# A change to a kernel

A Trainium2 kernel in raw Bass. Each change is traced through the code before it is run; then its result is given, and at the end why.

## The inputs

From the reference program:

~~~python
kernel_name = 'mk_lm_tower_d1_tok_ids256_r4_009238'
~~~

The reference program's inputs, by name, type and shape:

~~~text
x: int32 [8, 512]
L0_tok_base_embeddings: float32 [8000, 64]
L0_tok_rule_transform: float32 [100, 64, 64]
L0_tok_token_rules: int32 [8000]
L0_attn_Q: float32 [8, 32, 64]
L0_attn_K: float32 [8, 32, 64]
L0_attn_VO: float32 [8, 64, 64]
L0_ffn_Wg: float32 [64, 8]
L0_ffn_bg: float32 [8]
L0_ffn_bias: float32 [8]
L0_ffn_W1: float32 [8, 64, 128]
L0_ffn_b1: float32 [8, 128]
L0_ffn_W2: float32 [8, 128, 64]
L0_ffn_b2: float32 [8, 64]
~~~

## The kernel

This version passes the check below. Parts that the changes do not touch are left out, as marked.

~~~python
# ... lines 1 to 4 stand in the diff
COPIES = 8
def shape_constants():
    p = np.arange(128)
    eye = np.eye(128)
    before = (p[:, None] < p[None, :]).astype(np.float64)
    ramp = np.broadcast_to(p[None, :], (128, 128))
    cols = np.stack([p, p + 128], axis=1)
    c = np.arange(8)
    earlier = np.broadcast_to((c[None, :] < c[:, None]).reshape(1, 64), (128, 64))
    copy = (p % COPIES)[:, None]
    return np.concatenate([eye, before, ramp, cols, earlier, copy], axis=1).astype(np.float32)
def packed_weights(Q, K, VO, Wg, bg, gbias, W1, b1, W2, b2):
    H, R, D = Q.shape
    NE, _, HID = W1.shape
# ... lines 19 to 24 left out
    for hh in range(2):
# ... lines 26 to 32 left out
def lm_tower_kernel(nc, ids_in, table, rules, weights, consts, out, dims):
    F32, F32R, BF16, I32 = mybir.dt.float32, mybir.dt.float32r, mybir.dt.bfloat16, mybir.dt.int32
    ALU, ACT, AX = mybir.AluOpType, mybir.ActivationFunctionType, mybir.AxisListType
    B, T, VOCAB, D, NR, H, R, NE, HID = dims
    ROW = table.shape[1]
    J = T // 128
    NC = B * J
    QC = 8
    NQ = NC // QC
# ... lines 42 to 50 stand in the diff
    NPAIR = H // 2
    EPS = 1e-5
    SC = 1.0 / float(D) ** 0.5
    NSTAY = 2 * NPAIR * D + NPAIR * D + NE * D + NE + NE // 2 + 3 * NE
    NLOAD = 4 * 128 + NE * HID
    LEAD = 12
    ctx = ExitStack()
    with ctx:
        def sb(name, shape, dt=F32):
            return ctx.enter_context(nc.sbuf_tensor(name, shape, dt))
# ... lines 61 to 68 stand in the diff
        copy_f = cst[:, 386 + QC * QC:387 + QC * QC]
        earlier = cst[:, 386:386 + QC * QC].rearrange("p (c k) -> p c k", k=QC)
        before = sb("before", [128, 128], BF16)
        ones_bf = sb("ones_bf", [128, 128], BF16)
        stay = sb("stay", [128, NSTAY])
        at = 0
        parts = []
# ... lines 76 to 78 left out
        vo_blk = parts[0].rearrange("p (q t e) -> p q t e", q=NPAIR, t=2)
        vo_row0 = parts[1].rearrange("p (q e) -> p q e", q=NPAIR)
        w2_f = parts[2].rearrange("p (e d) -> p e d", e=NE)
        b1_f, b2_f, wg_f = parts[3], parts[4], parts[5]
# ... lines 83 to 89 stand in the diff
        wg_l = sb("wg_l", [128, NE], F32R)
# ... lines 91 to 98 stand in the diff
        qk_h = sb("qk_h", [128, 4, 512], F32R)
        qk_l = sb("qk_l", [128, 4, 512], F32R)
        mx = sb("mx", [128, 2, 4 * J])
        negm = sb("negm", [4 * J, 2, 128], F32R)
# ... lines 103 to 109 stand in the diff
        gt = sb("gt", [128, 8, J, NE])
# ... lines 111 to 150 stand in the diff
            out_done dve_chain pool_chain""".split()
        S = {n: sem(n) for n in names}
        e_got = [sem(f"e_got{q}") for q in range(NQ)]
        e_in_sem = [sem(f"e_in{i}") for i in range(NE_IN // 2)]
        y_loaded = [sem(f"y_loaded{b}") for b in range(B)]
        y_out_sem = [sem(f"y_out{i}") for i in range(4)]
        RING = 2
        XT, PROJ, MT, RT, VO_STEPS = 4, (5, 6, 7, 8), (13, 5), 6, (9, 11, 13, 14)
        XT2, GATE, UP, DOWN, BACK = 7, 8, (9, 10, 11, 12, 13, 14, 15, 15), (12, 15, 15), (1, 2, 3, 4)
        def last_products(k):
            def down(b):
# ... lines 162 to 168 left out
            return {0: [("down", B - 3, 3), ("xT2", B - 2, 0)],
# ... lines 170 to 176 left out
                    8: down(B - 2) + back(B - 2, (0, 1)),
                    9: back(B - 2, (2, 3)),
# ... lines 179 to 184 stand in the diff
                return last_products(k)
            if k == 0 and 0 <= b - 3 < B:
                todo.append(("down", b - 3, 3))
            if k == MT[1] and 0 <= b < B:
# ... lines 189 to 199 stand in the diff
                todo.append(("rt", b - 1, 0))
# ... lines 201 to 204 left out
            if k in VO_STEPS and 0 <= b - 1 < B:
                todo.append(("vo", b - 1, VO_STEPS.index(k)))
# ... lines 207 to 212 stand in the diff
        def ring(a):
            return bank[6 + slot[a] % RING]
        def drained(eng, a):
            n = slot[a] - RING
# ... lines 217 to 222 stand in the diff
                eng.wait_ge(S["rsum_ready"], b + 1)
            if kind == "vo":
                eng.wait_ge(S["vo_used"], J * b + i + 1)
# ... lines 226 to 241 left out
        def folded(eng, a):
            if term[a] >= 2:
                kind, b, i = sums[term[a] - 2]
                eng.wait_ge(S["h1_ready" if kind == "vo" else "h2_ready"], J * b + i + 1)
        def s_units(b, k):
            nb, kk = divmod(16 * b + k + LEAD, 16)
# ... lines 248 to 275 stand in the diff
                             ones_r[0:32, :].bitcast(F32)).then_inc(S["ks_one"], 16)
            def stack(b, g):
                if g == 0:
                    sp.wait_ge(S["qk_lo"], 4 * b + 4)
# ... lines 280 to 287 left out
            def max_row(b, half):
                sp.wait_ge(S["negm_ready"], 2 * b + half + 1)
                sp.dma_start(qs[96:97, b % 2, 4 * half:4 * half + 4, :].rearrange("o h (t n) -> o (h t) n", n=128).bitcast(F32),
                             negm[:, half, :].bitcast(F32)).then_inc(S["m_in"], 16)
                sp.wait_ge(S["m_in"], 32 * b + 16 * half + 16)
            for b in range(-2, B + 1):
                if 0 <= b - 1 < B:
# ... lines 295 to 297 left out
                    for hh in range(2):
                        sp.dma_start(srow[4 * hh:4 * hh + 4, :], ctxT[64 * hh:64 * hh + 1, (b - 1) % 2, :, :]).then_inc(S["srow_in"], 16)
                    sp.wait_ge(S["srow_in"], 32 * b)
                if 0 <= b + 1 < B:
# ... lines 302 to 311 stand in the diff
                for done in range(B - 3, B) if b == B else range(b - 3, b - 2) if b >= 3 else ():
                    sp.wait_ge(S["h2_ready"], J * (done + 1))
                    sp.dma_start(out[done].rearrange("(p j) d -> p j d", j=J),
                                 hbuf[:, done * J:(done + 1) * J, :]).then_inc(S["out_done"], 16)
            sp.wait_ge(S["out_done"], 16 * B)
# ... lines 317 to 341 stand in the diff
                _, b, i = a_
# ... lines 343 to 347 left out
                at = 0
                while width >= D:
# ... lines 350 to 353 left out
                    at += width
# ... lines 355 to 364 stand in the diff
                            fold(a, "vo_used", "h1_ready")
                        if a[0] == "back":
                            fold(a, "bk_used", "h2_ready")
# ... lines 368 to 383 stand in the diff
                for r in range(2):
                    ins = nc.scalar.copy(eT[0:D, g % 2, r * 256:(r + 1) * 256], bank[g % 2][64 * r:64 * r + 64, 0:256])
                ins.then_inc(S["eT_ok"], 1)
            for b in range(-2, B + 1):
                for k in range(16):
# ... lines 389 to 402 left out
                    if k % 4 == 3 and 0 <= b < B:
# ... lines 404 to 407 left out
                            act.wait_ge(S["srow_in"], 32 * (b - 1))
# ... lines 409 to 414 stand in the diff
                                act.wait_ge(S["proj_ps"], 4 * ab)
                            nc.scalar.copy(xs[:, 0, :], ring(a)[:]).then_inc(S["x_hi"], 1)
# ... lines 417 to 441 left out
                    if (b, k) in gate_exps:
                        act.wait_ge(S["gd_ready"], gate_exps.index((b, k)) + 1)
                        nc.scalar.activation(gs[:, 5, :], gs[:, 4, :], ACT.Exp).then_inc(S["ge_ready"], 1)
# ... lines 445 to 455 stand in the diff
                link(V.tensor_scalar(f, f, 0.0, float(size - 1), ALU.max, ALU.min))
# ... lines 457 to 462 left out
            V.tensor_scalar(ids[:, 1, :], f, idf[:, 1, 0:1], None, ALU.add).then_inc(S["ids_ok"], 1)
            V.memset(zrow[:], 0.0).then_inc(S["zero_set"], 1)
            V.tensor_copy(before[:], before_f).then_inc(S["cons_ok"], 1)
            V.memset(ones_bf[:], 1.0).then_inc(S["cons_ok"], 1)
            V.memset(ones_f[:], 1.0).then_inc(S["cons_ok"], 1)
# ... lines 468 to 509 stand in the diff
                link(V.tensor_scalar(ahead, both, (B * T).bit_length() - 1, None, ALU.logical_shift_right))
                link(V.tensor_scalar(at_in, both, TS - 1, 2, ALU.bitwise_and, ALU.logical_shift_left))
                link(V.tensor_tensor(past, nth, ahead, ALU.add))
                link(V.scalar_tensor_tensor(gap, past, float(NR - 1), rule_i[:, c0:c1], ALU.add, ALU.subtract))
# ... lines 514 to 535 stand in the diff
                else:
                    dve.wait_ge(S["h1_ready"], J * (b + 1))
                h4 = hbuf[:, b * J:(b + 1) * J, :]
                wide = [128, J, D]
                s_ = [ln_s[:, i, :] for i in range(8)]
                link(V.tensor_reduce(s_[0], h4, AX.X, ALU.add))
                link(V.tensor_scalar(s_[1], s_[0], 1.0 / D, None, ALU.mult))
                yield
                link(V.tensor_tensor(ln_c[:], h4, s_[1].unsqueeze(2).to_broadcast(wide), ALU.subtract))
                yield
                link(V.tensor_tensor(ln_q[:], ln_c[:], ln_c[:], ALU.mult))
                yield
                link(V.tensor_reduce(s_[2], ln_q[:], AX.X, ALU.add))
                link(V.tensor_scalar(s_[3], s_[2], 1.0 / D, EPS, ALU.mult, ALU.add))
                link(V.tensor_scalar(s_[4].bitcast(I32), s_[3].bitcast(I32), 1, None, ALU.logical_shift_right))
                yield
                link(V.tensor_scalar(s_[5].bitcast(I32), s_[4].bitcast(I32), -1.0, float(0x5F3759DF), ALU.mult, ALU.add))
                for i in range(3):
                    if i == 1:
                        yield
                    link(V.scalar_tensor_tensor(s_[6], s_[5], -0.5, s_[5], ALU.mult, ALU.mult))
# ... lines 557 to 563 stand in the diff
                l, eq, cand, oh1, l2, oh2, t1, t2 = (gt[:, i, :, :] for i in range(8))
# ... lines 565 to 592 left out
                link(V.tensor_tensor(t1, oh1, over_e(w1_), ALU.mult))
# ... lines 594 to 615 stand in the diff
                        n = 32 * nb + u
# ... lines 617 to 620 left out
                    for a in aux_at(b, k):
                        kind, ab, i = a
# ... lines 623 to 625 left out
                            V.tensor_tensor(lo_rows, ring(a)[64:128, :], lo_rows.bitcast(F32), ALU.subtract).then_inc(S["xs_ready"], 1)
# ... lines 627 to 647 left out
                        if kind == "vo":
# ... lines 649 to 652 left out
                            V.tensor_tensor(vtmp[:, term[a] % 2, :].rearrange("p (q t e) -> p t q e", t=2, e=D),
                                            ring(a)[:].rearrange("p (q t e) -> p t q e", t=2, e=D),
                                            rsum[:, i, :, :].unsqueeze(3).to_broadcast([128, 2, NPAIR, D]),
                                            ALU.mult).then_inc(S["vo_used"], 1)
        @block.tensor
# ... lines 658 to 705 stand in the diff
                out_ = ring(a)
                if kind == "xT":
                    pe.wait_ge(S["xn_ready"], b + 1)
# ... lines 709 to 718 stand in the diff
                    M(out_[:], wqk_h[:, i, :], xs[:, 0, :], start=True, stop=False)
                    M(out_[:], wqk_l[:, i, :], xs[:, 0, :], start=False, stop=True).then_inc(S["proj_ps"], 1)
                if kind == "gate":
                    pe.wait_ge(S["xs2_ready"], b + 1)
                    for j in range(J):
                        o = out_[:, j * NE:(j + 1) * NE]
                        M(o, xs[:, 1, j * 128:(j + 1) * 128], wg_h[:], start=True, stop=False)
                        last = M(o, xs[:, 1, j * 128:(j + 1) * 128], wg_l[:], start=False, stop=True)
# ... lines 727 to 754 left out
            for b in range(-2, B + 1):
                for k in range(16):
# ... lines 757 to 779 left out
                    if 0 <= b < B:
                        pair, ut = k // 4, k % 4
                        pe.wait_ge(S["exp_done"], 32 * b + 2 * k + 2)
                        pe.wait_ge(S["xa_ready"], b + 1)
# ... lines 784 to 790 stand in the diff
                    for a in aux_at(b, k):
# ... lines 792 to 802 left out
    table = np.zeros((COPIES, vocab, width + 4), np.float32)
    table[:, :, 0:width] = emb
    table[:, :, width] = kinds.astype(np.int32).view(np.float32)
    table = table.reshape(COPIES * vocab, -1)
# ... lines 807 to 814 left out
    heads, rank = weights[0].shape[0:2]
    experts, _, hidden = weights[5 + 1].shape
    lm_tower_kernel(nc, *args, out, (batch, seq, vocab, width, rules.shape[0], heads, rank, experts, hidden))
    return run_bass_kernel_spmd(nc, [arrays], core_ids=[0]).results[0]["out"]
~~~

## The check

Each version is built for the chip and then run in the instruction-level simulator with its race detector on. The run must end, and the outputs must be finite and agree with the reference within bounds. A version can fail by a data race, a semaphore race, a deadlock, NaN or inf, wrong values, a read of memory that it has not written, or a refusal by the build. The simulator fills memory that was never written with NaN and refuses most reads of bytes that still belong to an earlier tile.

## Change 1, to the kernel above

~~~diff
--- before.py
+++ after.py
@@ -1,4 +1,5 @@
 from contextlib import ExitStack
+from itertools import chain
 import numpy as np
 import concourse.bass as bass
 from concourse import mybir
@@ -42,9 +43,15 @@
     TS = 64
     SHIFT = 6
     GT = 512 // TS
-    MAXT = NR + (B * T - 1) // TS
-    NG = -(-MAXT // GT)
-    NGP = -(-NG // 2)
+    FIRST = 2 * J
+    SPAN = ((0, FIRST), (FIRST, NC))
+    NG = [-(-(NR + ((hi - lo) * 128 - 1) // TS) // GT) for lo, hi in SPAN]
+    BASE = (0, NG[0])
+    TOTAL = NG[0] + NG[1]
+    PAIRS = [[g] if g + 1 == end else [g, g + 1] for base, n in zip(BASE, NG) for end in (base + n,)
+             for g in range(base, base + n, 2)]
+    NP0 = -(-NG[0] // 2)
+    XNR, XAR = 2, 3
     NE_IN = 8
     AHEAD = 3
     WARM = 10
@@ -61,8 +68,8 @@
         def sem(name):
             return ctx.enter_context(nc.semaphore(name))
         bank = [ctx.enter_context(nc.psum_tensor(f"bank{i}", [128, 512], F32)) for i in range(8)]
-        emb_sorted = nc.dram_tensor("emb_sorted", (NG * 512, D), F32, kind="Internal").ap()
-        y_sorted = nc.dram_tensor("y_sorted", (NG * 512, D), F32, kind="Internal").ap()
+        emb_sorted = [nc.dram_tensor(f"emb_sorted{i}", (NG[i] * 512, D), F32, kind="Internal").ap() for i in range(2)]
+        y_sorted = [nc.dram_tensor(f"y_sorted{i}", (NG[i] * 512, D), F32, kind="Internal").ap() for i in range(2)]
         NPROB = 4
         cst = sb("cst", [128, 387 + QC * QC])
         ident, before_f, ramp_f, part_f = cst[:, 0:128], cst[:, 128:256], cst[:, 256:384], cst[:, 384:386]
@@ -83,7 +90,6 @@
         bg_f = parts[6].rearrange("p (i e) -> p i e", i=2)
         wqk_h = sb("wqk_h", [128, 4, 128], F32R)
         wqk_l = sb("wqk_l", [128, 4, 128], F32R)
-        vtmp = sb("vtmp", [128, 2, 8 * D])
         w1_h = sb("w1_h", [128, NE * HID], F32R)
         w1_l = sb("w1_l", [128, NE * HID], F32R)
         wg_h = sb("wg_h", [128, NE], F32R)
@@ -91,8 +97,9 @@
         ones_r = sb("ones_r", [32, 128], F32R)
         ones_f = sb("ones_f", [128, 128])
         hbuf = sb("hbuf", [128, NC, D])
-        xn = sb("xn", [128, NC, 2, D])
-        xa = sb("xa", [128, NC, D])
+        xn = sb("xn", [128, XNR, J, 2, D])
+        xn2 = sb("xn2", [128, J, 2, D])
+        xa = sb("xa", [128, XAR, J, D])
         pos = sb("pos", [128, NC], I32)
         mark = sb("mark", [1, 1])
         xs = sb("xs", [128, 2, 512], F32R)
@@ -103,7 +110,6 @@
         ctxT = sb("ctxT", [128, 2, NPAIR, 512])
         srow = sb("srow", [8, 512])
         rsum = sb("rsum", [128, J, 2, NPAIR])
-        acc = sb("acc", [128, 2, 8 * D])
         ln_c = sb("ln_c", [128, J, D])
         ln_q = sb("ln_q", [128, J, D])
         ln_s = sb("ln_s", [128, 8, J])
@@ -111,40 +117,43 @@
         gs = sb("gs", [128, 8, J])
         gi = sb("gi", [128, NE])
         comb = sb("comb", [128, J, NE])
-        hid = sb("hid", [HID, NE, 512])
+        r_sb = sb("r_sb", [128, NR * D])
+        hid = r_sb[:, 0:NE * 512].rearrange("p (e n) -> p e n", n=512)
+        vtmp = r_sb[:, NE * 512:NE * 512 + 16 * D].rearrange("p (i n) -> p i n", i=2)
+        acc = r_sb[:, NE * 512 + 16 * D:NE * 512 + 32 * D].rearrange("p (i n) -> p i n", i=2)
+        etok = ctxT[:].rearrange("p a q t -> p (a q t)")[:, 0:NC * ROW].rearrange("p (c e) -> p c e", e=ROW)
+        ids = sb("ids", [128, 2, NC], I32)
+        trow = sb("trow", [1, 2, 128], I32)
+        e_in = sb("e_in", [128, NE_IN, 4 * D])
+        y_out = sb("y_out", [TS, 4, GT * D])
+        eT = sb("eT", [128, 2, 512])
         with ExitStack() as part:
+            front = part.enter_context(nc.sbuf_tensor("front", [128, 4 * H * 512], F32))
+            load = front[:, 0:NLOAD]
+            wqk_f, w1_f = load[:, 0:512], load[:, 512:512 + NE * HID]
+            zrow = front[:, NLOAD:NLOAD + 1280]
             def tb(name, shape, dt=F32):
                 return part.enter_context(nc.sbuf_tensor(name, shape, dt))
-            ids = tb("ids", [128, 2, NC], I32)
             idf = tb("idf", [128, 2, NC])
-            load = tb("load", [128, NLOAD])
-            wqk_f, w1_f = load[:, 0:512], load[:, 512:512 + NE * HID]
-            etok = tb("etok", [128, NC, ROW])
             rule = tb("rule", [128, 2, NC])
             rule_i = tb("rule_i", [128, NC], I32)
-            oh = tb("oh", [128, NC, NR], BF16)
-            same = tb("same", [128, QC, NC])
+            oh = tb("oh", [128, NC - FIRST, NR], BF16)
+            same = tb("same", [128, QC, NC - FIRST])
             rank = tb("rank", [128, NC])
             sel = tb("sel", [128, QC, NR])
             cnt = tb("cnt", [128, 5, NR])
             cnt_i = tb("cnt_i", [128, 2, NR], I32)
             zero_nr = tb("zero_nr", [128, NR])
             trule = tb("trule", [128, 1])
-            trow = tb("trow", [1, 128], I32)
             slot_f = tb("slot_f", [128, QC])
             slot_i = tb("slot_i", [128, 11, QC], I32)
-            zrow = tb("zrow", [128, NG * 512 * D // 3 // 128])
-            r_sb = tb("r_sb", [128, NR * D])
-            e_in = tb("e_in", [128, NE_IN, 4 * D])
-            y_out = tb("y_out", [TS, 4, GT * D])
-            eT = tb("eT", [128, 2, 512])
         with ExitStack() as part:
             qs = part.enter_context(nc.sbuf_tensor("qs", [97, 2, H, 512], F32R))
             ks = part.enter_context(nc.sbuf_tensor("ks", [97, 2, H, 512], F32R))
             prob = part.enter_context(nc.sbuf_tensor("prob", [128, NPROB, 2, 512], F32))
         names = """scatters_issued xa_set xn2_ready stack_0 stack_1 stack_2 stack_3 cst_in ids_in
-            rules_in w_in zero_set zeroed ids_ok oh_ok cons_ok rz_ok ranked pos_ok trule_ok trowed trow_ok
-            scattered eT_ps eT_ok y_ps y_ok xn_ready xa_ready w_h ones_ok w_ok xT_ps x_hi xs_ready
+            rules_in w_in zero_set zeroed_0 zeroed_1 ids_ok oh_ok cons_ok rz_ok ranked pos_ok trule_ok trowed trow_ok
+            scattered_0 scattered_1 eT_ps eT_ok y_ps y_ok xn_ready xa_ready w_h ones_ok w_ok xT_ps x_hi xs_ready
             xT2_ps x2_hi xs2_ready proj_ps qk_hi qk_lo ks_one s_ps mx_done mt_ps negm_ready m_in
             st_ps exp_done pv_done ctx_copied srow_in rt_ps rsum_ready vo_ps vo_used h1_ready
             gate_ps gate_used gd_ready ge_ready up_ps relu_done dn_ps dn_ok bk_ps bk_used h2_ready
@@ -179,6 +188,10 @@
                     10: [("xT2", B - 1, 0), ("gate", B - 1, 0)],
                     11: up(B - 1, (0, 1)), 12: up(B - 1, (2, 3)), 13: up(B - 1, (4, 5)), 14: up(B - 1, (6, 7)),
                     15: down(B - 1) + back(B - 1, range(J))}[k]
+        X_AT = {(0, XT), (1, 10), (2, 12)} | {(nb, XT) for nb in range(3, B)}
+        R_AT = [(-1, 9 + g) for g in range(7)] + [(0, g // 2) for g in range(13)]
+        def proj_at(nb):
+            return {1: (11, 12, 13, 14), 2: (13, 14, 15, 15)}.get(nb, PROJ)
         def aux_at(b, k):
             todo = []
             if b == B:
@@ -189,11 +202,9 @@
                 todo.append(("mt", b, 1))
             if k in BACK and 0 <= b - 3 < B:
                 todo.append(("back", b - 3, BACK.index(k)))
-            late = 6 if b == -1 else 0
-            if k == XT + late and 0 <= b + 2 < B:
+            if (b + 2, k) in X_AT:
                 todo.append(("xT", b + 2, 0))
-            if k - late in PROJ and 0 <= b + 2 < B:
-                todo.append(("proj", b + 2, PROJ.index(k - late)))
+            todo += [("proj", b + 2, i) for i in range(4) if 0 <= b + 2 < B and proj_at(b + 2)[i] == k]
             if k == XT2 and 0 <= b - 2 < B:
                 todo.append(("xT2", b - 2, 0))
             if k == RT and 0 <= b - 1 < B:
@@ -207,6 +218,10 @@
             if 0 <= b - 2 < B:
                 todo += [("up", b - 2, e) for e in range(NE) if UP[e] == k]
                 todo += [("down", b - 2, p) for p in range(3) if DOWN[p] == k]
+            for g in range(TOTAL - BASE[1] + 1):
+                if R_AT[g] == (b, k):
+                    todo += [("rT", BASE[1] + g, 0)] if g < NG[1] else []
+                    todo += [("rule", BASE[1] + g - 1, 0)] if g else []
             return todo
         order = [a for b in range(-2, B + 1) for k in range(16) for a in aux_at(b, k)]
         slot = {a: n for n, a in enumerate(order)}
@@ -217,6 +232,10 @@
             if n < 0:
                 return
             kind, b, i = order[n]
+            if kind == "rT":
+                eng.wait_ge(S["eT_ok"], b + 1)
+            if kind == "rule":
+                eng.wait_ge(S["y_ok"], b + 1)
             if kind == "mt":
                 eng.wait_ge(S["negm_ready"], 2 * b + i + 1)
             if kind == "rt":
@@ -248,28 +267,37 @@
             return [(nb, 2 * kk), (nb, 2 * kk + 1)] if 0 <= nb < B else []
         gate_exps = [(b + 2, 15) for b in range(B - 2)] + [(B, 5), (B, 14)]
         NST = 3
+        es = [t.rearrange("(g p s) d -> p g (s d)", p=128, s=4) for t in emb_sorted]
+        ys = [t.rearrange("(g h m s) d -> g m h (s d)", h=2, m=TS, s=4) for t in y_sorted]
+        def load_pair(eng, n):
+            i = n >= NP0
+            g, at_ = PAIRS[n][0] - BASE[i], 2 * n % NE_IN
+            w = len(PAIRS[n])
+            eng.dma_start(e_in[:, at_:at_ + w, :], es[i][:, g:g + w, :]).then_inc(e_in_sem[n % (NE_IN // 2)], 16)
+        def store_group(eng, g):
+            i = g >= NG[0]
+            eng.dma_start(ys[i][g - BASE[i]], y_out[:, g % 4, :].rearrange("m (h n) -> m h n", h=2)).then_inc(y_out_sem[g % 4], 16)
+        def loaded(g):
+            n, r = next((n, p.index(g)) for n, p in enumerate(PAIRS) if g in p)
+            return n, 2 * n % NE_IN + r
         block = ctx.enter_context(nc.Block())
         @block.sync
         def _(sp):
             sp.dma_start(ids[:, 0, :], ids_in).then_inc(S["ids_in"], 16)
             sp.dma_start(cst[:], consts).then_inc(S["cst_in"], 16)
+            sp.dma_start(r_sb[0:D, :], rules).then_inc(S["rules_in"], 16)
+            sp.wait_ge(e_got[0], 16 * QC)
             sp.dma_start(stay[:], weights[:, 0:NSTAY]).then_inc(S["w_in"], 16)
-            sp.dma_start(load[:], weights[:, NSTAY:NSTAY + NLOAD]).then_inc(S["w_in"], 16)
-            sp.dma_start(r_sb[0:D, :], rules).then_inc(S["rules_in"], 16)
-            es = emb_sorted.rearrange("(g p s) d -> p g (s d)", p=128, s=4)
-            ys = y_sorted.rearrange("(g h m s) d -> g m h (s d)", h=2, m=TS, s=4)
-            sp.wait_ge(S["scattered"], 16 * NC)
-            for gp in range(NGP + AHEAD):
-                if gp < NGP:
-                    if gp >= NE_IN // 2:
-                        sp.wait_ge(S["eT_ps"], 2 * (gp - NE_IN // 2) + 2)
-                    n = min(2, NG - 2 * gp)
-                    at_ = 2 * gp % NE_IN
-                    sp.dma_start(e_in[:, at_:at_ + n, :], es[:, 2 * gp:2 * gp + n, :]).then_inc(e_in_sem[gp % (NE_IN // 2)], 16)
-                for q in (2 * (gp - AHEAD), 2 * (gp - AHEAD) + 1):
-                    if 0 <= q < NG:
-                        sp.wait_ge(S["y_ok"], q + 1)
-                        sp.dma_start(ys[q], y_out[:, q % 4, :].rearrange("m (h n) -> m h n", h=2)).then_inc(y_out_sem[q % 4], 16)
+            sp.dma_start(load, weights[:, NSTAY:NSTAY + NLOAD]).then_inc(S["w_in"], 16)
+            sp.wait_ge(S["scattered_0"], 16 * FIRST)
+            for n in range(NP0 + AHEAD):
+                if n < NP0:
+                    if n >= NE_IN // 2:
+                        sp.wait_ge(S["eT_ps"], PAIRS[n - NE_IN // 2][-1] + 1)
+                    load_pair(sp, n)
+                for g in PAIRS[n - AHEAD] if n >= AHEAD else ():
+                    sp.wait_ge(S["y_ok"], g + 1)
+                    store_group(sp, g)
             sp.wait_ge(S["ones_ok"], 1)
             for i in range(2):
                 sp.dma_start(ks[96:97, i, :, :].rearrange("o h (t n) -> o (h t) n", n=128).bitcast(F32),
@@ -302,10 +330,12 @@
                     stack(b + 1, 3)
                 if 0 <= b < B:
                     max_row(b, 1)
+                if b in (-1, 0):
+                    max_row(b + 1, 0)
                 if 0 <= b + 2 < B:
                     stack(b + 2, 0)
                     stack(b + 2, 1)
-                if 0 <= b + 1 < B:
+                if 1 <= b and b + 1 < B:
                     max_row(b + 1, 0)
                 if 0 <= b + 2 < B:
                     stack(b + 2, 2)
@@ -317,25 +347,56 @@
         @block.gpsimd
         def _(pool):
             pool.wait_ge(S["ids_ok"], 1)
-            for c in range(NC):
-                nc.gpsimd.indirect_dma_start(etok[:, c, :], None, table,
-                                             bass.IndirectOffsetOnAxis(ap=ids[:, 1, c:c + 1], axis=0)).then_inc(e_got[c // QC], 16)
+            def fetch(chunks):
+                for c in chunks:
+                    nc.gpsimd.indirect_dma_start(etok[:, c, :], None, table,
+                                                 bass.IndirectOffsetOnAxis(ap=ids[:, 1, c:c + 1], axis=0)).then_inc(e_got[c // QC], 16)
+            def place(i, chunks):
+                for c in chunks:
+                    if c % QC == 0:
+                        pool.wait_ge(S["pos_ok"], c // QC + 1)
+                    nc.gpsimd.indirect_dma_start(emb_sorted[i], bass.IndirectOffsetOnAxis(ap=pos[:, c:c + 1], axis=0),
+                                                 etok[:, c, 0:D], None).then_inc(S[f"scattered_{i}"], 16)
+                    if c == 2:
+                        nc.gpsimd.memset(mark[:], 0.0).then_inc(S["scatters_issued"], 1)
+            def bring(i, b):
+                for c in range(b * J, (b + 1) * J):
+                    nc.gpsimd.indirect_dma_start(hbuf[:, c, :], None, y_sorted[i],
+                                                 bass.IndirectOffsetOnAxis(ap=pos[:, c:c + 1], axis=0)).then_inc(y_loaded[b], 16)
+            def values(b):
+                pool.wait_ge(S["xn_ready"], b + 1)
+                if b >= XAR:
+                    pool.wait_ge(S["pv_done"], 16 * (b + 1 - XAR))
+                nc.gpsimd.tensor_copy(xa[:, b % XAR, :, 1:D], xn[:, b % XNR, :, 0, 1:D]).then_inc(S["xa_ready"], 1)
+            fetch(range(FIRST + 10))
+            pool.wait_ge(S["zeroed_0"], 16 * 3)
+            place(0, range(FIRST))
+            fetch(range(FIRST + 10, NC))
             nc.gpsimd.memset(xa[:], 1.0).then_inc(S["xa_set"], 1)
             pool.wait_ge(S["xa_set"], 1)
-            pool.wait_ge(S["zeroed"], 16 * 3)
-            for c in range(NC):
-                if c % QC == 0:
-                    pool.wait_ge(S["pos_ok"], c // QC + 1)
-                nc.gpsimd.indirect_dma_start(emb_sorted, bass.IndirectOffsetOnAxis(ap=pos[:, c:c + 1], axis=0),
-                                             etok[:, c, 0:D], None).then_inc(S["scattered"], 16)
-                if c == NC - 8:
-                    nc.gpsimd.memset(mark[:], 0.0).then_inc(S["scatters_issued"], 1)
             for q in range(4):
-                pool.wait_ge(y_out_sem[q], 16 * len(range(q, NG, 4)))
-            for b in range(B):
-                for c in range(b * J, (b + 1) * J):
-                    nc.gpsimd.indirect_dma_start(hbuf[:, c, :], None, y_sorted,
-                                                 bass.IndirectOffsetOnAxis(ap=pos[:, c:c + 1], axis=0)).then_inc(y_loaded[b], 16)
+                pool.wait_ge(y_out_sem[q], 16 * len(range(q, NG[0], 4)))
+            bring(0, 0)
+            pool.wait_ge(S["zeroed_1"], 16 * 4)
+            place(1, range(FIRST, FIRST + QC))
+            bring(0, 1)
+            values(0)
+            place(1, range(FIRST + QC, NC))
+            pool.wait_ge(S["scattered_1"], 16 * (NC - FIRST))
+            for n in range(NP0, len(PAIRS) + AHEAD):
+                if n < len(PAIRS):
+                    if n >= NE_IN // 2:
+                        pool.wait_ge(S["eT_ps"], PAIRS[n - NE_IN // 2][-1] + 1)
+                    load_pair(pool, n)
+                if n == NP0 + 1:
+                    values(1)
+                for g in PAIRS[n - AHEAD] if n >= NP0 + AHEAD else ():
+                    pool.wait_ge(S["y_ok"], g + 1)
+                    store_group(pool, g)
+            for q in range(4):
+                pool.wait_ge(y_out_sem[q], 16 * len(range(q, TOTAL, 4)))
+            for b in range(2, B):
+                bring(1, b)
             n = 0
             def fold(a_, done, ready):
                 nonlocal n
@@ -355,10 +416,8 @@
                     width //= 2
                 nc.gpsimd.tensor_tensor(hbuf[:, c, :], hbuf[:, c, :], src, ALU.add).then_inc(S[ready], 1)
             for b in range(-2, B + 1):
-                if b + 2 < B:
-                    pool.wait_ge(S["xn_ready"], b + 3)
-                    c = slice((b + 2) * J, (b + 3) * J)
-                    nc.gpsimd.tensor_copy(xa[:, c, 1:D], xn[:, c, 0, 1:D]).then_inc(S["xa_ready"], 1)
+                if 2 <= b + 2 < B:
+                    values(b + 2)
                 for k in range(16):
                     for a in aux_at(b, k):
                         if a[0] == "vo":
@@ -368,16 +427,19 @@
         @block.scalar
         def _(act):
             act.wait_ge(S["zero_set"], 1)
-            flat = emb_sorted.rearrange("(z p s) d -> z p (s d)", z=3, p=128)
-            for i in range(3):
-                act.dma_start(flat[i], zrow[:]).then_inc(S["zeroed"], 16)
+            for i, parts in enumerate((3, 4)):
+                if i:
+                    act.wait_ge(e_got[0], 16 * QC)
+                flat = emb_sorted[i].rearrange("(z p s) d -> z p (s d)", z=parts, p=128)
+                for z in range(parts):
+                    act.dma_start(flat[z], zrow[:, 0:NG[i] * 4 * D // parts]).then_inc(S[f"zeroed_{i}"], 16)
             act.wait_ge(S["w_in"], 16 * 2)
             nc.scalar.copy(wqk_h[:].rearrange("p o n -> p (o n)"), wqk_f).then_inc(S["w_h"], 1)
             nc.scalar.copy(w1_h[:], w1_f).then_inc(S["w_h"], 1)
             nc.scalar.copy(wg_h[:], wg_f).then_inc(S["w_h"], 1)
             act.wait_ge(S["cons_ok"], 3)
             nc.scalar.copy(ones_r[:], ones_f[0:32, :]).then_inc(S["ones_ok"], 1)
-            for g in range(NG):
+            for g in range(NG[0]):
                 act.wait_ge(S["eT_ps"], g + 1)
                 if g >= 2:
                     act.wait_ge(S["y_ps"], g - 1)
@@ -409,6 +471,16 @@
                         nc.scalar.copy(ctxT[:, b % 2, pair, :], bank[5][:]).then_inc(S["ctx_copied"], 1)
                     for a in aux_at(b, k):
                         kind, ab, i = a
+                        if kind == "rT":
+                            act.wait_ge(S["eT_ps"], ab + 1)
+                            act.wait_ge(S["y_ps"], ab - 1)
+                            for r in range(2):
+                                ins = nc.scalar.copy(eT[0:D, ab % 2, r * 256:(r + 1) * 256], ring(a)[64 * r:64 * r + 64, 0:256])
+                            ins.then_inc(S["eT_ok"], 1)
+                        if kind == "rule":
+                            act.wait_ge(S["y_ps"], ab + 1)
+                            act.wait_ge(y_out_sem[ab % 4], 16 * (ab // 4))
+                            nc.scalar.copy(y_out[:, ab % 4, :], ring(a)[0:TS, :]).then_inc(S["y_ok"], 1)
                         if kind == "xT":
                             act.wait_ge(S["xT_ps"], ab + 1)
                             if ab >= 1:
@@ -445,11 +517,11 @@
         @block.vector
         def _(dve):
             V = nc.vector
-            chain = [0]
+            linked = [0]
             def link(ins):
-                chain[0] += 1
+                linked[0] += 1
                 ins.then_inc(S["dve_chain"], 1)
-                dve.wait_ge(S["dve_chain"], chain[0])
+                dve.wait_ge(S["dve_chain"], linked[0])
             def wrap_clamp(f, tmp, size):
                 link(V.tensor_scalar(tmp, f, 0.0, float(size), ALU.is_lt, ALU.mult))
                 link(V.tensor_tensor(f, f, tmp, ALU.add))
@@ -468,42 +540,40 @@
             V.memset(r_sb[D:128, :], 0.0).then_inc(S["rz_ok"], 1)
             V.memset(eT[D:128, :, :], 0.0).then_inc(S["rz_ok"], 1)
             link(V.memset(zero_nr[:], 0.0))
-            dve.wait_ge(S["w_h"], 3)
-            V.tensor_tensor(wqk_l[:].rearrange("p o n -> p (o n)"), wqk_f,
-                            wqk_h[:].rearrange("p o n -> p (o n)").bitcast(F32), ALU.subtract).then_inc(S["w_ok"], 1)
-            V.tensor_tensor(w1_l[:], w1_f, w1_h[:].bitcast(F32), ALU.subtract).then_inc(S["w_ok"], 1)
-            V.tensor_tensor(wg_l[:], wg_f, wg_h[:].bitcast(F32), ALU.subtract).then_inc(S["w_ok"], 1)
-            for hh in range(2):
-                r = slice(64 * hh, 64 * hh + 64)
-                V.tensor_tensor(vo_blk[r, :, hh, :], vo_blk[r, :, hh, :], vo_row0[r, :, :], ALU.subtract).then_inc(S["w_ok"], 1)
-            V.tensor_scalar(gi[:], ramp_f[:, 0:NE], 1000.0, None, ALU.add).then_inc(S["w_ok"], 1)
-            for q in range(NQ):
+            def look(i, q):
                 c0, c1 = q * QC, (q + 1) * QC
+                lo = SPAN[i][0]
                 rf, rt = rule[:, 0, c0:c1], rule[:, 1, c0:c1]
                 dve.wait_ge(e_got[q], 16 * QC)
                 link(V.tensor_copy(rf, etok[:, c0:c1, D].bitcast(I32)))
                 wrap_clamp(rf, rt, NR)
-                V.tensor_tensor(oh[:, c0:c1, :], ramp_f[:, 0:NR].unsqueeze(1).to_broadcast([128, QC, NR]),
+                yield
+                V.tensor_tensor(oh[:, c0 - lo:c1 - lo, :], ramp_f[:, 0:NR].unsqueeze(1).to_broadcast([128, QC, NR]),
                                 rf.unsqueeze(2).to_broadcast([128, QC, NR]), ALU.is_equal).then_inc(S["oh_ok"], 1)
-                link(V.tensor_tensor(same[:, :, 0:c1], rule[:, 0, 0:c1].unsqueeze(1).to_broadcast([128, QC, c1]),
-                                     rf.unsqueeze(2).to_broadcast([128, QC, c1]), ALU.is_equal))
-                link(V.tensor_tensor(same[:, :, c0:c1], same[:, :, c0:c1], earlier, ALU.mult))
-                link(V.tensor_reduce(rank[:, c0:c1], same[:, :, 0:c1], AX.X, ALU.add))
+                dve.wait_ge(S["oh_ok"], q + 1)
+                yield
+                w = c1 - lo
+                link(V.tensor_tensor(same[:, :, 0:w], rule[:, 0, lo:c1].unsqueeze(1).to_broadcast([128, QC, w]),
+                                     rf.unsqueeze(2).to_broadcast([128, QC, w]), ALU.is_equal))
+                link(V.tensor_tensor(same[:, :, w - QC:w], same[:, :, w - QC:w], earlier, ALU.mult))
+                yield
+                link(V.tensor_reduce(rank[:, c0:c1], same[:, :, 0:w], AX.X, ALU.add))
                 link(V.tensor_copy(rule_i[:, c0:c1], rf))
             cum, tot = bank[4][:, 0:NR], bank[5][:, 0:NR]
             more, ends, first, key = (cnt[:, i, :] for i in range(4))
-            dve.wait_ge(S["oh_ok"], NQ)
-            dve.wait_ge(S["ranked"], 1)
-            link(V.tensor_scalar(cnt_i[:, 0, :], tot, 1.0, -1.0, ALU.max, ALU.add))
-            link(V.tensor_scalar(cnt_i[:, 1, :], cnt_i[:, 0, :], SHIFT, None, ALU.logical_shift_right))
-            link(V.tensor_copy(more, cnt_i[:, 1, :]))
-            link(V.tensor_tensor_scan(ends, more, zero_nr[:], 0.0, ALU.add, ALU.add))
-            link(V.tensor_tensor(first, ends, more, ALU.subtract))
-            link(V.scalar_tensor_tensor(key, first, float(B * T), cum, ALU.mult, ALU.add))
-            for q in range(NQ):
+            def starts(i):
+                dve.wait_ge(S["ranked"], i + 1)
+                link(V.tensor_scalar(cnt_i[:, 0, :], tot, 1.0, -1.0, ALU.max, ALU.add))
+                link(V.tensor_scalar(cnt_i[:, 1, :], cnt_i[:, 0, :], SHIFT, None, ALU.logical_shift_right))
+                link(V.tensor_copy(more, cnt_i[:, 1, :]))
+                link(V.tensor_tensor_scan(ends, more, zero_nr[:], 0.0, ALU.add, ALU.add))
+                link(V.tensor_tensor(first, ends, more, ALU.subtract))
+                link(V.scalar_tensor_tensor(key, first, float(B * T), cum, ALU.mult, ALU.add))
+            def slots(i, q):
                 c0, c1 = q * QC, (q + 1) * QC
-                both, nth, ahead, at_in, past, gap, tile_, hi, mid, lo, two = (slot_i[:, i, :] for i in range(11))
-                link(V.tensor_tensor(sel[:], oh[:, c0:c1, :], key.unsqueeze(1).to_broadcast([128, QC, NR]), ALU.mult))
+                lo = SPAN[i][0]
+                both, nth, ahead, at_in, past, gap, tile_, hi, mid, low, two = (slot_i[:, j, :] for j in range(11))
+                link(V.tensor_tensor(sel[:], oh[:, c0 - lo:c1 - lo, :], key.unsqueeze(1).to_broadcast([128, QC, NR]), ALU.mult))
                 link(V.tensor_reduce(slot_f[:], sel[:], AX.X, ALU.add))
                 link(V.tensor_tensor(both, slot_f[:], rank[:, c0:c1], ALU.add))
                 link(V.tensor_scalar(nth, both, SHIFT, (B * T >> SHIFT) - 1, ALU.logical_shift_right, ALU.bitwise_and))
@@ -514,22 +584,45 @@
                 link(V.scalar_tensor_tensor(past, nth, 1.0, gap, ALU.min, ALU.mult))
                 link(V.tensor_tensor(tile_, past, rule_i[:, c0:c1], ALU.add))
                 link(V.tensor_scalar(hi, tile_, 2, 8, ALU.logical_shift_right, ALU.logical_shift_left))
-                link(V.tensor_scalar(lo, tile_, 3, None, ALU.bitwise_and))
+                link(V.tensor_scalar(low, tile_, 3, None, ALU.bitwise_and))
                 link(V.tensor_tensor(two, hi, at_in, ALU.bitwise_or))
-                V.tensor_tensor(pos[:, c0:c1], two, lo, ALU.bitwise_or).then_inc(S["pos_ok"], 1)
+                V.tensor_tensor(pos[:, c0:c1], two, low, ALU.bitwise_or).then_inc(S["pos_ok"], 1)
                 dve.wait_ge(S["pos_ok"], q + 1)
-                if q == 0:
-                    link(V.tensor_scalar(cnt[:, 4, :], ends, part_f[:, 0:1], None, ALU.is_le))
-                    link(V.tensor_reduce(trule[:], cnt[:, 4, :], AX.X, ALU.add))
-                    V.tensor_scalar(trule[:], trule[:], float(NR - 1), float(D), ALU.min, ALU.mult).then_inc(S["trule_ok"], 1)
-            dve.wait_ge(S["trowed"], 1)
-            V.tensor_copy(trow[:], bank[7][0:1, 0:128]).then_inc(S["trow_ok"], 1)
-            for g in range(NG):
+            def tile_rules(i):
+                link(V.tensor_scalar(cnt[:, 4, :], ends, part_f[:, 0:1], None, ALU.is_le))
+                link(V.tensor_reduce(trule[:], cnt[:, 4, :], AX.X, ALU.add))
+                V.tensor_scalar(trule[:], trule[:], float(NR - 1), float(D), ALU.min, ALU.mult).then_inc(S["trule_ok"], 1)
+                dve.wait_ge(S["trowed"], i + 1)
+                V.tensor_copy(trow[:, i, :], bank[7][0:1, 0:128]).then_inc(S["trow_ok"], 1)
+            def run(steps):
+                for _ in steps:
+                    pass
+            run(look(0, 0))
+            starts(0)
+            slots(0, 0)
+            tile_rules(0)
+            run(look(1, 1))
+            dve.wait_ge(S["w_h"], 3)
+            V.tensor_tensor(wqk_l[:].rearrange("p o n -> p (o n)"), wqk_f,
+                            wqk_h[:].rearrange("p o n -> p (o n)").bitcast(F32), ALU.subtract).then_inc(S["w_ok"], 1)
+            V.tensor_tensor(w1_l[:], w1_f, w1_h[:].bitcast(F32), ALU.subtract).then_inc(S["w_ok"], 1)
+            V.tensor_tensor(wg_l[:], wg_f, wg_h[:].bitcast(F32), ALU.subtract).then_inc(S["w_ok"], 1)
+            for hh in range(2):
+                r = slice(64 * hh, 64 * hh + 64)
+                V.tensor_tensor(vo_blk[r, :, hh, :], vo_blk[r, :, hh, :], vo_row0[r, :, :], ALU.subtract).then_inc(S["w_ok"], 1)
+            V.tensor_scalar(gi[:], ramp_f[:, 0:NE], 1000.0, None, ALU.add).then_inc(S["w_ok"], 1)
+            later = chain(look(1, 2), look(1, 3))
+            for g in range(NG[0]):
                 dve.wait_ge(S["y_ps"], g + 1)
                 if g >= 4:
                     dve.wait_ge(y_out_sem[g % 4], 16 * (g // 4))
                 V.tensor_copy(y_out[:, g % 4, :], bank[2 + g % 2][0:TS, :]).then_inc(S["y_ok"], 1)
-            dve.wait_ge(S["scattered"], 16 * NC)
+                if g >= 6:
+                    next(later, None)
+            run(later)
+            starts(1)
+            slots(1, 1)
+            tile_rules(1)
             def layernorm(b, done):
                 if done == "xn_ready":
                     dve.wait_ge(y_loaded[b], 16 * J)
@@ -557,7 +650,12 @@
                     link(V.tensor_tensor(s_[7], s_[6], s_[3], ALU.mult))
                     link(V.scalar_tensor_tensor(s_[5], s_[7], 1.5, s_[5], ALU.add, ALU.mult))
                 yield
-                V.tensor_tensor(xn[:, b * J:(b + 1) * J, :, :], ln_c[:].unsqueeze(2).to_broadcast([128, J, 2, D]),
+                if done == "xn_ready" and b >= XNR:
+                    dve.wait_ge(S["xT_ps"], b + 1 - XNR)
+                    dve.wait_ge(S["xa_ready"], b + 1 - XNR)
+                if done == "xn2_ready" and b >= 1:
+                    dve.wait_ge(S["xT2_ps"], b)
+                V.tensor_tensor(xn[:, b % XNR] if done == "xn_ready" else xn2[:], ln_c[:].unsqueeze(2).to_broadcast([128, J, 2, D]),
                                 s_[5].unsqueeze(2).unsqueeze(3).to_broadcast([128, J, 2, D]), ALU.mult).then_inc(S[done], 1)
             def gate(b, logits):
                 dve.wait_ge(S["gate_ps"], b + 1)
@@ -594,22 +692,24 @@
                 link(V.tensor_tensor(t2, oh2, over_e(w2_), ALU.mult))
                 link(V.tensor_tensor(comb[:], t1, t2, ALU.add))
             gating = iter(())
+            norms = []
+            N_AT = {1: (-1, 3), 2: (0, 8), 3: (0, 12)}
             for b in range(-2, B + 1):
                 if b == -2:
-                    for _ in layernorm(0, "xn_ready"):
-                        pass
-                parts = iter(())
+                    run(layernorm(0, "xn_ready"))
                 for k in range(16):
+                    if (b, k) == (-2, 9):
+                        slots(1, 2)
+                        slots(1, 3)
                     if k == 0 and 0 <= b - 2 < B - 2:
-                        parts = layernorm(b - 2, "xn2_ready")
-                    if k == (12 if b == -1 else 8) and b + 3 < B:
-                        parts = layernorm(b + 3, "xn_ready")
+                        norms.append(layernorm(b - 2, "xn2_ready"))
+                    norms += [layernorm(nb, "xn_ready") for nb in range(1, B) if N_AT.get(nb, (nb - 3, 8)) == (b, k)]
+                    for _ in range(2 if b == 0 else 1):
+                        while norms and next(norms[0], norms) is norms:
+                            norms.pop(0)
                     if (b, k) in ((B - 1, 15), (B, 9)):
                         for _ in layernorm(B - 2 if b < B else B - 1, "xn2_ready"):
                             pass
-                    next(parts, None)
-                    if b == -1 and k >= 12:
-                        next(parts, None)
                     if k == 0 or k in ((9, 10, 11, 12) if b < B else (2, 3, 4, 5, 7, 11, 12, 13, 14, 15)):
                         next(gating, None)
                     for nb, u in s_units(b, k):
@@ -658,48 +758,61 @@
         def _(pe):
             M = nc.tensor.matmul
             pe.wait_ge(S["cons_ok"], 2)
-            for q in range(NQ):
-                pe.wait_ge(S["oh_ok"], q + 1)
-                for c in range(q * QC, (q + 1) * QC):
-                    M(bank[4][:, 0:NR], before[:], oh[:, c, :], start=c == 0, stop=c == NC - 1)
-                    last = M(bank[5][:, 0:NR], ones_bf[:], oh[:, c, :], start=c == 0, stop=c == NC - 1)
-            last.then_inc(S["ranked"], 1)
-            pe.wait_ge(S["trule_ok"], 1)
-            M(bank[7][0:1, 0:128], trule[:], ident, start=True, stop=True).then_inc(S["trowed"], 1)
-            pe.wait_ge(S["trow_ok"], 1)
+            def count(i):
+                lo, hi = SPAN[i]
+                for c in range(lo, hi):
+                    if c % QC == 0:
+                        pe.wait_ge(S["oh_ok"], c // QC + 1)
+                    M(bank[4][:, 0:NR], before[:], oh[:, c - lo, :], start=c == lo, stop=c == hi - 1)
+                    last = M(bank[5][:, 0:NR], ones_bf[:], oh[:, c - lo, :], start=c == lo, stop=c == hi - 1)
+                last.then_inc(S["ranked"], 1)
+                pe.wait_ge(S["trule_ok"], i + 1)
+                M(bank[7][0:1, 0:128], trule[:], ident, start=True, stop=True).then_inc(S["trowed"], 1)
+                pe.wait_ge(S["trow_ok"], i + 1)
+            tile_at = {}
+            def columns(g):
+                i = g >= NG[0]
+                t = (g - BASE[i]) * GT
+                n = max(0, t + GT - max(t, NR))
+                tile_at[g] = [s * D for s in range(t, t + GT - n)]
+                if n:
+                    first = t + GT - n - NR
+                    tile_at[g] += nc.values_load_multi_w_load_instructions(
+                        trow[0:1, i, first:first + n], engines=[mybir.EngineType.PE], min_val=0, max_val=(NR - 1) * D,
+                        skip_runtime_bounds_check_because="clamped above")[1]
+            def turn(g, out_):
+                n, at_ = loaded(g)
+                pe.wait_ge(e_in_sem[n % (NE_IN // 2)], 16 * (n // (NE_IN // 2) + 1))
+                for i in range(2):
+                    last = nc.tensor.transpose(out_[:, i * 128:(i + 1) * 128], e_in[:, at_, 2 * i * D:2 * (i + 1) * D], ident)
+                last.then_inc(S["eT_ps"], 1)
+            def apply(g, out_):
+                pe.wait_ge(S["eT_ok"], g + 1)
+                for s in range(GT):
+                    col = s % 2 * 256 + s % 4 // 2 * 128 + s // 4 * TS
+                    at_ = tile_at[g][s]
+                    last = M(out_[0:TS, s * D:(s + 1) * D], eT[:, g % 2, col:col + TS],
+                             r_sb[:, at_:at_ + D] if isinstance(at_, int) else r_sb[:, bass.ds(at_, D)],
+                             start=True, stop=True)
+                last.then_inc(S["y_ps"], 1)
+            count(0)
             pe.wait_ge(S["rules_in"], 16)
             pe.wait_ge(S["rz_ok"], 2)
             pe.wait_ge(S["scatters_issued"], 1)
             for _ in range(WARM):
                 M(bank[5][:, 0:384], ident, cst[:, 0:384], start=True, stop=True)
-            for g in range(NG + 1):
-                if g < NG:
-                    n = max(0, (g + 1) * GT - max(g * GT, NR))
-                    at_next = [s * D for s in range(g * GT, (g + 1) * GT - n)]
-                    if n:
-                        first = (g + 1) * GT - n - NR
-                        at_next += nc.values_load_multi_w_load_instructions(
-                            trow[0:1, first:first + n], engines=[mybir.EngineType.PE], min_val=0, max_val=(NR - 1) * D,
-                            skip_runtime_bounds_check_because="clamped above")[1]
-                    pe.wait_ge(e_in_sem[g // 2 % (NE_IN // 2)], 16 * (g // NE_IN + 1))
+            for g in range(NG[0] + 1):
+                if g < NG[0]:
+                    columns(g)
                     if g >= 2:
                         pe.wait_ge(S["eT_ok"], g - 1)
-                    for i in range(2):
-                        last = nc.tensor.transpose(bank[g % 2][:, i * 128:(i + 1) * 128],
-                                                   e_in[:, g % NE_IN, 2 * i * D:2 * (i + 1) * D], ident)
-                    last.then_inc(S["eT_ps"], 1)
+                    turn(g, bank[g % 2])
                 if g >= 1:
-                    q = g - 1
-                    pe.wait_ge(S["eT_ok"], q + 1)
-                    if q >= 2:
-                        pe.wait_ge(S["y_ok"], q - 1)
-                    for s in range(GT):
-                        col = s % 2 * 256 + s % 4 // 2 * 128 + s // 4 * TS
-                        last = M(bank[2 + q % 2][0:TS, s * D:(s + 1) * D], eT[:, q % 2, col:col + TS],
-                                 r_sb[:, at[s]:at[s] + D] if q * GT + s < NR else r_sb[:, bass.ds(at[s], D)],
-                                 start=True, stop=True)
-                    last.then_inc(S["y_ps"], 1)
-                at = at_next
+                    if g >= 3:
+                        pe.wait_ge(S["y_ok"], g - 2)
+                    apply(g - 1, bank[2 + (g - 1) % 2])
+            count(1)
+            pe.wait_ge(S["y_ok"], NG[0])
             pe.wait_ge(S["w_ok"], 6)
             def aux(a):
                 kind, b, i = a
@@ -709,10 +822,15 @@
                 if kind == "xT2":
                     pe.wait_ge(S["xn2_ready"], b + 1)
                 drained(pe, a)
+                if kind == "rT":
+                    columns(b)
+                    turn(b, out_)
+                if kind == "rule":
+                    apply(b, out_)
                 if kind in ("xT", "xT2"):
                     for j in range(J):
-                        last = nc.tensor.transpose(out_[:, j * 128:(j + 1) * 128],
-                                                   xn[:, b * J + j, :, :].rearrange("p t d -> p (t d)"), ident)
+                        tile_ = xn[:, b % XNR, j] if kind == "xT" else xn2[:, j]
+                        last = nc.tensor.transpose(out_[:, j * 128:(j + 1) * 128], tile_.rearrange("p t d -> p (t d)"), ident)
                     last.then_inc(S[kind + "_ps"], 1)
                 if kind == "proj":
                     pe.wait_ge(S["xs_ready"], b + 1)
@@ -784,7 +902,7 @@
                         if ut == 0 and NPAIR * b + pair >= 1:
                             pe.wait_ge(S["ctx_copied"], NPAIR * b + pair)
                         for hh in range(2):
-                            last = M(bank[5][64 * hh:64 * hh + 64, :], xa[:, b * J + ut, :],
+                            last = M(bank[5][64 * hh:64 * hh + 64, :], xa[:, b % XAR, ut, :],
                                      prob[:, (16 * b + k) % NPROB, hh, :], start=(ut == 0), stop=(ut == J - 1))
                         last.then_inc(S["pv_done"], 1)
                     score_tile()
~~~

### Trace

Step 1, the hunks in order.
- Imports: `chain`. Constants: `FIRST`, `SPAN`, per-span `NG`, `BASE`, `PAIRS`, `NP0`, `XNR`, `XAR`.
- `emb_sorted` and `y_sorted` become two DRAM tensors each.
- `xn` and `xa` become rings; `xn2` is new.
- `hid`, `vtmp` and `acc` become views of `r_sb`; `etok` becomes a view of `ctxT`; `load` and `zrow` become views of `front`, whose scope closes before `qs`, `ks` and `prob` open. `ids`, `e_in`, `y_out`, `eT` become persistent.
- Semaphores: `zeroed_0/1` and `scattered_0/1`.
- Schedule: `X_AT`, `R_AT`, `proj_at`, new aux kinds `rT` and `rule`, and new cases in `drained`.
- SP: span-0 loads and stores, `max_row` moved. Pool: `fetch`, `place`, `bring`, `values`, span-1 loads and stores.
- ACT: two zeroings, group copies in aux. DVE: `look`, `starts`, `slots`, `tile_rules`, a `norms` queue. PE: `count`, `columns`, `turn`, `apply`.

Step 2, sizes. `NQ` is 4 from `look(1, 3)`, so NC = 32; J = 4 and B = 8. UP has eight entries (NE = 8), and four pairs give H = 8. With D = 64, `r_sb` must hold 8*512 + 32*64 = 6144 floats, so NR is at least 96. `R_AT` has 20 entries, so NG[1] is at most 19. Zeroing in 3 parts needs the old NG and NG[0] to be multiples of 3. NR = 100 fits all of it: NG = [ceil(115/8), ceil(147/8)] = [15, 19], TOTAL = 34, NP0 = 8, and 18 pairs. `zrow` slices are 15*256/3 = 1280 and 19*256/4 = 1216, within 1280. These sizes are inferred, but they agree with every constant.

Step 3, load ring. Is an `e_in` slot overwritten early? n = 8 uses columns 0 and 1 and waits `eT_ps` for PAIRS[4][-1]+1 = 10, the last reader. The reader waits `16 * (8 // 4 + 1)` = 48 on semaphore 0, after n = 0, 4, 8. n = 17 holds group 33 in one column. This closes on the wait in the Pool loop.

Step 4, `y_out` and `eT`. Group 15 writes slot 3 after `y_out_sem[3]` reaches 48: groups 3, 7 and 11. Group 33 waits 16*8 on semaphore 1, after groups 1 through 29. `eT` reuse waits `y_ps` for ab-1, which means groups through ab-2 were applied. Aux order is rT(g), rule(g-1), and the last trip (0,6) holds rule 33 alone. No overwrite appears.

Step 5, could Pool's `values(1)` block the loads that PE needs? It comes after the loads for n = 8 and 9 and waits for `xn_ready` 2. Layernorm 1 starts at (-1,3) and takes seven trips, ending at (-1,9), before anything on DVE needs a later group. PE's rT 15 at (-1,9) needs only n = 8. Layernorm 2 starts at (0,8), after rule 33 at (0,6), so `bring(1, 2)` can finish. No cycle is seen.

Step 6, rings of `xn` and `xa`. Layernorm 2 overwrites slot 0 after `xT_ps` 1 and `xa_ready` 1; layernorm 3 after 2 and 2. `values(3)` overwrites `xa` slot 0 after `pv_done` 16, which is all of batch 0. `xn2` waits for `xT2_ps` b. Both rings hold.

Step 7, `etok` inside `ctxT`. 32 chunks of 68 floats are 2176, and `ctxT` has 4096. ACT first writes `ctxT` at (0,3). Before that, at (-1,9), ACT waits `eT_ps` 16, which follows a PE wait on a load that Pool issued after `pool.wait_ge(S["scattered_1"], 16 * (NC - FIRST))`. The scatters' reads are therefore complete.

Step 8, `vtmp`, `acc`, `hid` inside `r_sb`. The last reader is rule 33 on PE at (0,6). `vtmp` is first written at (1,9) after the vo product, which PE issues later. Matmuls complete in program order, as the Trainium skill's TensorE page states. `acc` waits on `vo_used`, and `hid` follows at b = 2. Closed. The `hid` view needs HID = 128; the lines using it are left out.

Step 9, `front` under `qs`. `front` is 4*8*512 = 16384 floats: exactly `qs` (8192 floats) then `ks` (8192). `load` takes 512 + 1024 = 1536 floats. `zrow` is floats 1536 to 2816, which is `qs` parity 0, heads 3, 4 and half of 5. `load` has its readers closed: PE waits `w_ok` 6 before any projection, and the stack waits on the projection.

Step 10, who still reads `zrow` when `qs` parity 0 is written? The readers are ACT's DMAs, `act.dma_start(flat[z], zrow[:, ...]).then_inc(S[f"zeroed_{i}"], 16)`. The span-1 ones raise `zeroed_1`, and its only waiter is `pool.wait_ge(S["zeroed_1"], 16 * 4)`. Unchanged left-out lines cannot name that new semaphore. On Pool the wait stands after `bring(0, 0)`.

Now the writer. SP at b = -2 runs `stack(0, 0)` after `sp.wait_ge(S["qk_lo"], 4 * b + 4)` = 4. That follows proj 0 at (-2,5..8), xT 0, and `xn_ready` 1, which waits `y_loaded[0]` at 64, raised by `bring(0, 0)`. Going back further: `y_out_sem`, `y_ok`, `scattered_0`, `zeroed_0`. Nothing in this chain has seen `zeroed_1`.

Step 11, could another wait close it? `slots(1, 2)` and `look` wait on `e_got`, whose fetches precede the `zeroed_1` wait. The first DVE wait behind it is `y_loaded[1]`, at (-1,3); the first PE wait on a Pool load behind it is rT 15 at (-1,9). The first score units of batch 0 fall at (-1,4), and proj 0's results are due around (-2,8), so the stack waits on neither. ACT's issue of the DMAs is not their completion: the Trainium skill's DMA page names the completion semaphore as the only ordering, and these are different queues from SP. Previously Pool waited for all zeroing before its first scatter, which covered every later `qs` write. Here the read of `zrow` and the write of `qs` are unordered. The stack's exact destinations are left out, but it must fill `qs` rows 0 to 95 of every head for batch 0.

Step 12, `prob` over `oh`, `rank`, `sel`. `slots(1, 3)` ends at (-2,9) on DVE, before the maxima that the exponentials depend on. The first `prob` write follows it. `ks` lies beyond float 8192, clear of `zrow`, so the early ones-row DMA is safe.

Step 13, weighing. The one fault found is the unordered reuse of `zrow` bytes by `qs`. In time the zeroing would normally finish far earlier, so values would be right, but a detector that follows semaphores would report it. The doubt lies in the hidden stack destinations and in how the detector treats DMA. The forecast is a data race.

Verdict before the run: it fails with a data race (chance of passing: 30 in 100).

### Result

The version failed with a data race.

~~~text
RaceCondition: Single-core race (core 0)
WRITE(qs) without proper synchronization with prior op READ(front) that updates zeroed_1 to 64, but this WRITE only waited on zeroed_1 >= 0. Both are SDMA packets (numbered per (queue, engine) ring, over the whole run, in the order their producers registered them): prior is packets on HWDGE queue of Activation (qActDynamicHW) engines 0,1,2,3,4,5,6,7,8,9,10,11,12,13,14,15 (#6 on engine 0); current is packets on HWDGE queue of SP (qSPDynamicHW) engines 0,1,2,3,4,5,6,7,8,9,10,11,12,13,14,15 (#33 on engine 0): different DMA queues, and nothing but a waited semaphore orders packets across queues. R [cut]
Prior Instruction I-1330 : ACT DMACopy out=[dt.float32@emb_sorted1_set+466944:[[1216, 128], [1, 1216]]] in=[dt.float32@front_set+1536:[[16384, 128], [1, 1216]]] queue=qActDynamicHW mode=Copy oob_is_err=True cce_op=AluOpType.bypass single_packet=False ant_dge_precooked=True  update:S[zeroed_1]+=16
Current Instruction I-108 :  SP DMACopy out=[dt.float32@qs_set+1024:[[8192, 32], [1, 1024]]] in=[dt.float32@qk_h_set+65536:[[2048, 32], [1, 1024]]] queue=qSPDynamicHW mode=Copy oob_is_err=True cce_op=AluOpType.bypass single_packet=False ant_dge_precooked=False  update:S[stack_1]+=16
~~~

## Trying a fix

Steps 10 and 11 found this fault. The prior READ(front), at front+1536 and 1216 wide, is ACT's last zeroing DMA, raising `zeroed_1` to 64; the WRITE at qs+1024 is SP's stack DMA. One repair is to give SP that completion before any `qs` write, by one wait ahead of them all.

~~~diff
--- before.py
+++ after.py
@@ -300,4 +300,5 @@
                     store_group(sp, g)
             sp.wait_ge(S["ones_ok"], 1)
+            sp.wait_ge(S["zeroed_1"], 16 * 4)
             for i in range(2):
                 sp.dma_start(ks[96:97, i, :, :].rearrange("o h (t n) -> o (h t) n", n=128).bitcast(F32),
~~~

Four DMAs of 16 make 64, the whole count, so every later SP write into the old `front` bytes follows the reads. No cycle arises: ACT issues those DMAs after only `zero_set` and `e_got[0]`, both before it needs anything from this part of SP. The first zeroing is already closed through `scattered_0`. The remaining risk is a later fault in the rings or reused views, which the stopped run never reached. Chance of passing: 80 in 100.

The patched version stopped with an error in the simulator.

~~~text
RuntimeError: Attempt to update semaphore #177 e_in0 in software dma but it must start at 0 and instead its value is 32
~~~

### A second try, on top of the first

The qs race is not reported again: the run now stops on another fault, which the first hid. `e_in0` stands at 32 when a software DMA first raises it. SP's hardware loads n = 0 and 4 gave it two increments of 16; Pool's load n = 8 then takes the same `e_in_sem[n % (NE_IN // 2)]`. Change 1 set this off by moving the second span's `load_pair` to Pool. `store_group` has the same slip on `y_out_sem[g % 4]`, where SP stored groups 0 to 14. One repair is semaphores that only Pool's DMAs raise, with counts restarted at `NP0` and `NG[0]`. Groups 15 to 18 must still follow the old stores, so ACT waits for both sets. Returning the work to SP would undo the change.

~~~diff
--- before.py
+++ after.py
@@ -161,7 +161,7 @@
         S = {n: sem(n) for n in names}
         e_got = [sem(f"e_got{q}") for q in range(NQ)]
-        e_in_sem = [sem(f"e_in{i}") for i in range(NE_IN // 2)]
+        e_in_sem = [sem(f"e_in{i}") for i in range(NE_IN)]
         y_loaded = [sem(f"y_loaded{b}") for b in range(B)]
-        y_out_sem = [sem(f"y_out{i}") for i in range(4)]
+        y_out_sem = [sem(f"y_out{i}") for i in range(8)]
         RING = 2
         XT, PROJ, MT, RT, VO_STEPS = 4, (5, 6, 7, 8), (13, 5), 6, (9, 11, 13, 14)
@@ -274,8 +274,10 @@
             g, at_ = PAIRS[n][0] - BASE[i], 2 * n % NE_IN
             w = len(PAIRS[n])
-            eng.dma_start(e_in[:, at_:at_ + w, :], es[i][:, g:g + w, :]).then_inc(e_in_sem[n % (NE_IN // 2)], 16)
+            eng.dma_start(e_in[:, at_:at_ + w, :], es[i][:, g:g + w, :]).then_inc(
+                e_in_sem[i * (NE_IN // 2) + n % (NE_IN // 2)], 16)
         def store_group(eng, g):
             i = g >= NG[0]
-            eng.dma_start(ys[i][g - BASE[i]], y_out[:, g % 4, :].rearrange("m (h n) -> m h n", h=2)).then_inc(y_out_sem[g % 4], 16)
+            eng.dma_start(ys[i][g - BASE[i]], y_out[:, g % 4, :].rearrange("m (h n) -> m h n", h=2)).then_inc(
+                y_out_sem[4 * i + g % 4], 16)
         def loaded(g):
             n, r = next((n, p.index(g)) for n, p in enumerate(PAIRS) if g in p)
@@ -396,5 +398,5 @@
                     store_group(pool, g)
             for q in range(4):
-                pool.wait_ge(y_out_sem[q], 16 * len(range(q, TOTAL, 4)))
+                pool.wait_ge(y_out_sem[4 + q], 16 * len(range(NG[0] + (q - NG[0]) % 4, TOTAL, 4)))
             for b in range(2, B):
                 bring(1, b)
@@ -481,5 +483,7 @@
                         if kind == "rule":
                             act.wait_ge(S["y_ps"], ab + 1)
-                            act.wait_ge(y_out_sem[ab % 4], 16 * (ab // 4))
+                            act.wait_ge(y_out_sem[ab % 4], 16 * len(range(ab % 4, NG[0], 4)))
+                            if ab - NG[0] >= 4:
+                                act.wait_ge(y_out_sem[4 + ab % 4], 16 * ((ab - NG[0]) // 4))
                             nc.scalar.copy(y_out[:, ab % 4, :], ring(a)[0:TS, :]).then_inc(S["y_ok"], 1)
                         if kind == "xT":
@@ -784,5 +788,7 @@
             def turn(g, out_):
                 n, at_ = loaded(g)
-                pe.wait_ge(e_in_sem[n % (NE_IN // 2)], 16 * (n // (NE_IN // 2) + 1))
+                late = g >= NG[0]
+                pe.wait_ge(e_in_sem[late * (NE_IN // 2) + n % (NE_IN // 2)],
+                           16 * ((n - late * NP0) // (NE_IN // 2) + 1))
                 for i in range(2):
                     last = nc.tensor.transpose(out_[:, i * 128:(i + 1) * 128], e_in[:, at_, 2 * i * D:2 * (i + 1) * D], ident)
~~~

Each Pool semaphore now starts at 0 at its first software DMA. Recounted with the trace's sizes, load 8 gives 16 and load 16 gives 48; group 19 waits for one late store of its slot, group 33 for four. Pool's last waits are 64, 80, 80 and 80, 19 stores in all. Eight more semaphores are taken, and `e_in0` is only #177, so room is likely. Later parts of the kernel remain unrun. Chance of passing: 77 in 100.

The patched version passed the check.

The pass confirms both cures for the simulator only, as the patched version was not run on a chip. The wait ahead of the stacks orders the last reads of `zrow`. It also holds the early `ks` row, which lies clear of `zrow`; that overlap is given up. Pool keeps its loads and stores, on eight more semaphores. The `y_out_sem` split was never run alone. In the order of q, Pool's last waits are 80, 80, 64 and 80.

## Why change 1 failed

The rule for the first fault stands in the message and in the Trainium skill's DMA page: nothing but a waited completion semaphore orders transfers on different queues. In the first kernel, Pool waited for all zeroing before any scatter, and that covered every later `qs` write.

A chip has the same missing order. A late read would likely put finite stacked values only into padding rows, because Pool waits before scattering and `bring` gathers only at `pos`, so harm to the output is unclear and not run.

The second fault has its own rule: a semaphore must stand at 0 when a software DMA first uses it. The second message states it, and the same page asks for a dedicated semaphore that is 0 at first DMA use. Before the change SP issued all these loads and stores, so no semaphore of `e_in_sem` or `y_out_sem` was raised from both kinds of queue.

The trace in hindsight. Steps 9 to 11 decided the first result, and the message bears out three inferred widths: 16384 for `front`, 1536 for `load` and 1216 for a zeroing slice. It does not fix NR. It also settles two doubts: a stack copy writes those bytes, and the detector pairs two DMAs on different queues. One clause of step 11 is false: `slots(1, 2)` has no wait on `e_got`, only `look` does; the step's conclusion stands. Step 10 named `stack(0, 0)` as the writer, but I-108 raises `stack_1`, which points to `stack(0, 1)`, the next stack in SP's order, behind the same `qk_lo` wait. Steps 2 and 9 inferred NR, HID and D; steps 10 and 11 rested on left-out stack destinations. Step 13's remark that zeroing "would normally finish far earlier" is a timing guess, not run.

The trace missed the second fault. Steps 3 and 4 counted increments rightly but did not ask which engine raised them: step 3's 48 adds SP's loads 0 and 4 to Pool's load 8, and step 4's 16*8 mixes SP's and Pool's stores. The patched version passed with the two kinds kept apart.

To carry over. When a scratch buffer is overlaid by a later tensor and its DMA reads are split over several semaphores, trace each write that lands on bytes still being read back to a wait on the semaphore of those reads; a wait placed on another engine counts only if the writer's own chain passes through it. When DMAs move from SP or ACT to Pool, also check that each semaphore they raise stands at 0 at its first software DMA; where earlier work has raised it, give the moved DMAs semaphores of their own and restart the counts.
